# A change to a kernel

A Trainium2 kernel in raw Bass. Each change is traced through the code before it is run; then its result is given, and at the end why.

## The kernel

This version passes the check below. Parts that the changes do not touch are left out, as marked.

~~~python
from contextlib import ExitStack
import numpy as np
import concourse.bass as bass
from concourse import mybir
from concourse.alu_op_type import AluOpType as ALU
ACT = mybir.ActivationFunctionType
AX = mybir.AxisListType
# ... lines 8 to 13 stand in the diff
GB = 4
G = B // GB
G_PAIRS = G // 2
W = GB * P
LN_EPS = 1e-5
def allocator(nc, ctx, tag):
# ... lines 20 to 24 left out
    def sb(name, shape, dt=F32):
        return ctx.enter_context(nc.sbuf_tensor(f"{tag}_{name}", shape, dt))
    def ps(name, shape, dt=F32):
        return ctx.enter_context(nc.psum_tensor(f"{tag}_{name}", shape, dt))
    def sem(name):
        held.append(nc.alloc_semaphore(f"{tag}_{name}"))
        return held[-1]
    return sb, ps, sem
class Norm:
    UNROLL = 8
    def __init__(self, sb, sem):
# ... lines 36 to 78 left out
        ins = nc.vector.tensor_scalar(out4[:, b, :], X[:, n, :], norm.mean[:, bass.ds(n, 1)], norm.rstd[:, bass.ds(n, 1)],
                                      ALU.subtract, ALU.mult)
# ... lines 81 to 83 left out
class Chain:
    def __init__(self, eng, sem, base=0, done=0):
        self.eng, self.sem, self.base, self.done = eng, sem, base, done
# ... lines 87 to 90 left out
def laplacian(nc, sh, w, S):
    with ExitStack() as ctx:
        sb, ps, sem = allocator(nc, ctx, "lap")
# ... lines 94 to 96 left out
        cols = sb("cols", [P, 6])
# ... lines 98 to 105 left out
        block = ctx.enter_context(nc.Block())
        @block.sync
        def _(sp):
            sp.dma_start(adj[:, :], w["adj"]).then_inc(loaded, 16)
        @block.gpsimd
        def _(pool):
            pool.memset(ones[:, :], 1.0).then_inc(ones_ok, 1)
        @block.tensor
        def _(pe):
            pe.wait_ge(loaded, 16)
            pe.wait_ge(ones_ok, 1)
            nc.tensor.matmul(p[:, 0:1], adj[:, :], ones[:, :], start=True, stop=True).then_inc(sums_mm, 1)
            for n in range(2):
                pe.wait_ge(steps, (12, 14)[n])
                nc.tensor.transpose(p[:, 0:P], work[:, :], sh.ident[:, :]).then_inc(turn_mm, 1)
        @block.scalar
        def _(act):
            act.wait_ge(steps, 7)
            nc.scalar.activation(root, degree, ACT.Sqrt).then_inc(root_ok, 1)
# ... lines 125 to 148 left out
def tridiagonal(nc, sh, S, G, tri):
    with ExitStack() as ctx:
        sb, ps, sem = allocator(nc, ctx, "tri")
        below = sb("below", [P, P])
        before = sb("before", [P, P])
        after = sb("after", [P, P])
# ... lines 155 to 192 left out
        block = ctx.enter_context(nc.Block())
        @block.gpsimd
        def _(pool):
            for m in (below, before, after, ones):
                pool.memset(m[:, :], 1.0).then_inc(masks, 1)
            pool.wait_ge(masks, 4)
            pool.affine_select(out=below[:, :], in_=below[:, :], compare_op=ALU.is_gt, fill=0.0, base=0,
                               pattern=[[-1, P]], channel_multiplier=1).then_inc(masks, 1)
            pool.affine_select(out=before[:, :], in_=before[:, :], compare_op=ALU.is_equal, fill=0.0, base=-1,
                               pattern=[[-1, P]], channel_multiplier=1).then_inc(masks, 1)
            pool.affine_select(out=after[:, :], in_=after[:, :], compare_op=ALU.is_equal, fill=0.0, base=1,
                               pattern=[[-1, P]], channel_multiplier=1).then_inc(masks, 1)
        @block.scalar
        def _(act):
            with act.Fori(0, P - 2) as k:
                act.wait_ge(norm_mm, k + 1)
                nc.scalar.activation(nrm[:, :], p_n[:, 0:1], ACT.Sqrt).then_inc(norm_ok, 1)
                act.wait_ge(v_mm, k + 1)
                nc.scalar.copy(v_row[:, :], p_v[:, 0:P]).then_inc(v_ok, 1)
# ... lines 212 to 227 left out
        def _(dve):
# ... lines 229 to 233 left out
            with dve.Fori(0, P - 2) as k:
# ... lines 235 to 238 left out
                nc.vector.tensor_scalar(sgn2[:, :], p_s[:, 1:2], 0.0, 2.0, ALU.is_ge, ALU.mult).then_inc(hs, 1)
# ... lines 240 to 287 left out
def eigenvalues(nc, sh, tri, scaled, lam):
    PARTS, ROUNDS, UNROLL = 64, 2, 8
    POINTS = PARTS - 1
# ... lines 291 to 293 left out
    with ExitStack() as ctx:
        sb, ps, sem = allocator(nc, ctx, "eval")
# ... lines 296 to 307 left out
        count = sb("count", [P, POINTS])
# ... lines 309 to 320 left out
        block = ctx.enter_context(nc.Block())
        @block.gpsimd
        def _(pool):
            exact = dict(allow_small_or_imprecise_dtypes=True)
            pool.iota(kk[:, :], pattern=[[1, POINTS]], base=1, channel_multiplier=0, **exact).then_inc(iota_ok, 1)
            pool.iota(kk_all[:, :], pattern=[[1, POINTS]], base=1, channel_multiplier=POINTS, **exact).then_inc(iota_ok, 1)
            pool.iota(j[:, :], pattern=[[0, 1]], base=0, channel_multiplier=1, **exact).then_inc(iota_ok, 1)
            pool.iota(j_row[:, :], pattern=[[1, P]], base=0, channel_multiplier=0, **exact).then_inc(iota_ok, 1)
            pool.memset(ones[:, :], 1.0).then_inc(iota_ok, 1)
        @block.tensor
        def _(pe):
            pe.wait_ge(iota_ok, 5)
            pe.wait_ge(found_ok, 1)
            nc.tensor.matmul(p_found[:, 0:1], found[:, :], ones[:, :], start=True, stop=True).then_inc(found_mm, 1)
# ... lines 335 to 398 left out
        sb, ps, sem = allocator(nc, ctx, "evec")
# ... lines 400 to 436 left out
        block = ctx.enter_context(nc.Block())
        @block.gpsimd
        def _(pool):
            pool.iota(rev[:, :], pattern=[[-1, P]], base=P, channel_multiplier=0,
                      allow_small_or_imprecise_dtypes=True).then_inc(iota_ok, 1)
            pool.partition_all_reduce(lmax[:, :], lam[:, :], P, bass.bass_isa.ReduceOp.absmax).then_inc(lam_max, 1)
        @block.scalar
        def _(act):
            act.wait_ge(sq_ok, 1)
            nc.scalar.activation(s2[:, :], s1[:, :], ACT.Sqrt).then_inc(root_ok, 1)
# ... lines 447 to 527 left out
def back_and_refine(nc, sh, S, G, Y, U, UT):
    NEAR = 4e-6
    with ExitStack() as ctx:
        sb, ps, sem = allocator(nc, ctx, "ref")
# ... lines 532 to 539 left out
        E = sb("E", [P, P])
        ones = sb("ones", [P, P])
        cols = sb("cols", [P, 3])
# ... lines 543 to 547 left out
        block = ctx.enter_context(nc.Block())
        @block.gpsimd
        def _(pool):
            pool.memset(ones[:, :], 1.0).then_inc(ones_ok, 1)
# ... lines 552 to 608 left out
def l0_gnn(nc, sh, w):
    X = sh.X
    with ExitStack() as ctx:
        sb, ps, sem = allocator(nc, ctx, "l0g")
        U = sb("U", [P, P])
        UT = sb("UT", [P, P])
        with ExitStack() as inner:
            sbi, _, _ = allocator(nc, inner, "eig")
# ... lines 617 to 630 left out
        b1 = sb("b1", [P, 1])
        b2 = sb("b2", [P, P])
# ... lines 633 to 650 left out
        block = ctx.enter_context(nc.Block())
        @block.sync
        def _(sp):
            sp.dma_start(w1[:, :], w["L0_gnn_W1"]).then_inc(loaded, 16)
            sp.dma_start(w2[:, :], w["L0_gnn_W2"]).then_inc(loaded, 16)
            sp.dma_start(b1[:, :], w["L0_gnn_b1"].rearrange("(p a) -> p a", a=1)).then_inc(loaded, 16)
            sp.dma_start(b2[:, :], w["L0_gnn_b2"].partition_broadcast(P)).then_inc(loaded, 16)
# ... lines 658 to 677 left out
        def _(act):
            norm_deviation(nc, act, norm, sh)
            act.wait_ge(loaded, 16 * 4)
            with act.Fori(0, G_PAIRS) as i:
                for s in range(2):
                    g = i * 2 + s
                    act.wait_ge(agg_mm, g + 1)
                    nc.scalar.copy(agg[:, s, :], p_a[:, s, :]).then_inc(agg_ok, 1)
                for s in range(2):
                    g = i * 2 + s
                    act.wait_ge(h_mm, g + 1)
                    nc.scalar.activation(h[:, s, :], p_h[:, s, :], ACT.Relu, bias=b1[:, :]).then_inc(h_ok, 1)
# ... lines 690 to 709 left out
def l1_gnn(nc, sh, w):
    H = w["L1_gnn_W1"].shape[0]
    C = H // P
    X = sh.X
    with ExitStack() as ctx:
        sb, ps, sem = allocator(nc, ctx, "l1g")
# ... lines 716 to 766 left out
        y_ok = sem("y_ok")
        y_mm = sem("y_mm")
        x_ok = sem("x_ok")
        block = ctx.enter_context(nc.Block())
        @block.sync
        def _(sp):
            sp.dma_start(adj[:, :], w["adj"]).then_inc(loaded, 16)
            sp.dma_start(w1n[:, :, :], w["L1_gnn_W1"].rearrange("(c p) d -> p c d", p=P)).then_inc(loaded, 16)
            sp.dma_start(w2n[:, :], w["L1_gnn_W2"]).then_inc(loaded, 16)
            for k, name in enumerate(("b1", "g1", "be1")):
                sp.dma_start(vec1[:, k, :], w["L1_gnn_" + name].rearrange("(c p) -> p c", p=P)).then_inc(loaded, 16)
            for k, name in enumerate(("b2", "g2", "be2")):
                sp.dma_start(vec2[:, k:k + 1], w["L1_gnn_" + name].rearrange("(p a) -> p a", a=1)).then_inc(loaded, 16)
        @block.gpsimd
        def _(pool):
            pool.memset(ones[:, :], 1.0).then_inc(ones_ok, 1)
# ... lines 783 to 892 left out
        def _(pe):
# ... lines 894 to 928 left out
            with pe.Fori(0, G // 2) as i:
                for s in range(2):
                    g = i * 2 + s
                    pe.wait_ge(y_ok, g + 1)
# ... lines 933 to 936 left out
                    ins.then_inc(y_mm, 1)
SLOPE = 0.2
def l2_gnn(nc, sh, w):
    HEADS, DH = w["L2_gnn_a"].shape
    E = w["L2_gnn_src"].shape[0]
# ... lines 942 to 945 left out
    X = sh.X
    assert T * E <= 512 and U * E <= 512 and T * BH <= 512
    with ExitStack() as ctx:
        sb, ps, sem = allocator(nc, ctx, "l2g")
# ... lines 950 to 996 left out
        p_y = ps("p_y", [P, 2, 512])
# ... lines 998 to 1019 left out
        y_mm = sem("y_mm")
        y_ok = sem("y_ok")
        o_mm = sem("o_mm")
        x_ok = sem("x_ok")
        block = ctx.enter_context(nc.Block())
        LOADS = 8
        @block.sync
        def _(sp):
            sp.dma_start(adj[:, :], w["adj"]).then_inc(loaded, 16)
            for k, name in enumerate(("W_lin", "W_val", "W_out")):
                sp.dma_start(wn[:, k, :], w["L2_gnn_" + name]).then_inc(loaded, 16)
            sp.dma_start(a_b[:, :], w["L2_gnn_a"].rearrange("h d -> (h d)").partition_broadcast(P)).then_inc(loaded, 16)
            sp.dma_start(ends_i[:, 0, :], w["L2_gnn_src"].rearrange("(t p) -> p t", p=P)).then_inc(loaded, 16)
            sp.dma_start(ends_i[:, 1, :], w["L2_gnn_dst"].rearrange("(t p) -> p t", p=P)).then_inc(loaded, 16)
            sp.dma_start(src_ri[:, :], w["L2_gnn_src"].partition_broadcast(P)).then_inc(loaded, 16)
        @block.gpsimd
        def _(pool):
            small = dict(allow_small_or_imprecise_dtypes=True)
            pool.iota(order[:, :], pattern=[[P, T]], base=0, channel_multiplier=1, **small).then_inc(iota_ok, 1)
            pool.iota(place_r[:, :], pattern=[[1, E]], base=0, channel_multiplier=0, **small).then_inc(iota_ok, 1)
            pool.iota(node[:, :], pattern=[[0, 1]], base=0, channel_multiplier=1, **small).then_inc(iota_ok, 1)
            pool.iota(node_r[:, :], pattern=[[1, P]], base=0, channel_multiplier=0, **small).then_inc(iota_ok, 1)
            pool.memset(tiny[:, :], 1e-8).then_inc(iota_ok, 1)
        @block.vector
        def _(dve):
# ... lines 1045 to 1085 left out
            nc.vector.scalar_tensor_tensor(out=last[:, :], in0=upto[:, :], scalar=-1.0, in1=order[:, :],
                                           op0=ALU.add, op1=ALU.is_equal).then_inc(pre, 1)
# ... lines 1088 to 1094 left out
            nc.vector.tensor_copy(wT[:, :, :], p_y[:, 1, 0:3 * P].rearrange("p (k n) -> p k n", k=3)).then_inc(pre, 1)
# ... lines 1096 to 1127 left out
            nc.vector.tensor_copy(top_e[:, :, :], p_y[:, 1, 0:T * BH].rearrange("p (t k) -> p t k", t=T)).then_inc(soft, 1)
# ... lines 1129 to 1154 left out
        def _(act):
# ... lines 1156 to 1158 left out
            with act.Fori(0, G // 2) as i:
                for s in range(2):
                    g = i * 2 + s
                    act.wait_ge(turn_mm, g + 1)
                    nc.scalar.copy(xt[:, s, :], p_y[:, s, :]).then_inc(xt_ok, 1)
# ... lines 1164 to 1175 left out
            with act.Fori(0, G // 2) as i:
                for s in range(2):
                    g = i * 2 + s
                    act.wait_ge(y_mm, g + 1)
                    nc.scalar.copy(yT[:, s, :], p_y[:, s, :]).then_inc(y_ok, 1)
        @block.tensor
        def _(pe):
# ... lines 1183 to 1248 left out
            with pe.Fori(0, G // 2) as i:
# ... lines 1250 to 1257 left out
                for s in range(2):
                    g = i * 2 + s
                    pe.wait_ge(av_ok, g + 1)
                    for b in range(GB):
                        for t in range(T):
                            ins = nc.tensor.matmul(p_y[:, s, bass.ts(b, P)], av[:, s, t, bass.ts(b, P)], src_e[:, t, :],
                                                   start=t == 0, stop=t == T - 1)
                    ins.then_inc(y_mm, 1)
                for s in range(2):
                    g = i * 2 + s
                    pe.wait_ge(y_ok, g + 1)
# ... lines 1269 to 1273 left out
def l2_scores(nc, sh, w):
    M, K = w["L2_ffn_att_src"].shape
# ... lines 1276 to 1286 stand in the diff
        sb, ps, sem = allocator(nc, ctx, "l2s")
        norm = Norm(sb, sem)
# ... lines 1289 to 1298 left out
        z_own = sb("z_own", [P, B, M])
        sums = sb("sums", [P, B, MSG])
# ... lines 1301 to 1311 stand in the diff
        g_dst = sb("g_dst", [P, 2, TB, DST])
        z = sb("z", [P, 2, TB, M])
        msg = sb("msg", [P, 2, TB, MSG])
        row1 = sb("row1", [P, 2, TB, P])
        graph1 = sb("graph1", [P, 2, TB, B])
        wide = sb("wide", [P, 2, B, MSG])
        p_t = ps("p_t", [P, 2, 512])
        p_h = ps("p_h", [P, 2, 512])
        p_sum = ps("p_sum", [P, 3, 512])
# ... lines 1321 to 1327 stand in the diff
        xt_ok = sem("xt_ok")
        h_mm = sem("h_mm")
        h_ok = sem("h_ok")
        own_seq = sem("own_seq")
# ... lines 1332 to 1341 stand in the diff
        rows_in = [sem("rows_in_0"), sem("rows_in_1")]
        z_seq = sem("z_seq")
# ... lines 1344 to 1346 left out
        tile_mm = sem("tile_mm")
        all_mm = sem("all_mm")
# ... lines 1349 to 1425 stand in the diff
            sp.dma_start(wg[:, :], w["L2_ffn_W_gat"]).then_inc(loaded, 16)
            sp.dma_start(att[:, 0, :], w["L2_ffn_att_src"].rearrange("m k -> (m k)").partition_broadcast(P)).then_inc(loaded, 16)
            sp.dma_start(att[:, 1, :], w["L2_ffn_att_dst"].rearrange("m k -> (m k)").partition_broadcast(P)).then_inc(loaded, 16)
            for k, name in enumerate(("b_gat", "ln_gamma", "ln_beta")):
                sp.dma_start(affine[:, k, :], w["L2_ffn_" + name].partition_broadcast(P)).then_inc(loaded, 16)
            sp.wait_ge(own_seq, 8)
            sp.dma_start(table_src.rearrange("(b n) f -> n b f", n=P), own[:, :, :]).then_inc(tables_ok, 16)
            sp.dma_start(table_dst.rearrange("(b n) f -> n b f", n=P), dst_row[:, :, :]).then_inc(tables_ok, 16)
            sp.wait_ge(tables_ok, 32)
        @block.gpsimd
        def _(pool):
            pool.iota(col_r[:, :], pattern=[[1, P]], base=0, channel_multiplier=0, **small).then_inc(iota_ok, 1)
            pool.wait_ge(own_seq, 3)
            pool.partition_all_reduce(bound[:, :], top[:, :], P, bass.bass_isa.ReduceOp.max).then_inc(top_ok, 1)
            pool.wait_ge(tables_ok, 32)
            turns = pool.value_load(pairs[0:1, 0:1], min_val=1, max_val=L // (2 * TB))
            def gather(j, s):
                pool.wait_ge(idx_ok, j + 1)
                pool.sem_inc(idx_seen, 1)
                for k in range(TB):
                    pool.indirect_dma_start(out=g_src[:, s, k, :], out_offset=None, in_=table_src,
                                            in_offset=bass.IndirectOffsetOnAxis(ap=idx[:, s, 0, k:k + 1], axis=0))\
# ... lines 1448 to 1456 left out
            for s in range(2):
                pool.wait_ge(rows_in[s], (turns + 1) * (2 * TB * 16))
                pool.sem_inc(idx_seen, 1)
        @block.vector
        def _(dve):
# ... lines 1462 to 1501 left out
            dve.wait_ge(own_exp, 1)
            nc.vector.tensor_tensor(feats.rearrange("p b (m k) -> p b m k", m=M), feats.rearrange("p b (m k) -> p b m k", m=M),
# ... lines 1504 to 1513 stand in the diff
                    dve.wait_ge(idx_ok, j + 1)
                    nc.vector.tensor_tensor(row1[:, s, :, :], col.broadcast_to([P, TB, P]),
                                            idx[:, s, 2, :].unsqueeze(2).broadcast_to([P, TB, P]), ALU.is_equal)
                elif part == 1:
                    nc.vector.tensor_tensor(graph1[:, s, :, :], col[:, :, 0:B].broadcast_to([P, TB, B]),
                                            idx[:, s, 3, :].unsqueeze(2).broadcast_to([P, TB, B]), ALU.is_equal)
                    dve.wait_ge(rows_in[s], fills * (2 * TB * 16))
                    nc.vector.tensor_tensor(z[:, s, :, :], g_src[:, s, :, F:MSG], g_dst[:, s, :, 0:M], ALU.add).then_inc(z_seq, 1)
                elif part == 2:
# ... lines 1523 to 1525 left out
                elif part == 3:
# ... lines 1527 to 1529 left out
                else:
                    dve.wait_ge(w_ok, j + 1)
                    nc.vector.tensor_tensor(msg[:, s, :, 0:F].rearrange("p t (m k) -> p t m k", m=M),
                                            g_src[:, s, :, 0:F].rearrange("p t (m k) -> p t m k", m=M),
                                            msg[:, s, :, F:MSG].unsqueeze(3).broadcast_to([P, TB, M, K]), ALU.mult).then_inc(msg_ok, 1)
            PARTS = {2: 0, 3: 1, 4: 2, 5: 3, 7: 4}
            def widen(j, s, fills_next):
                dve.wait_ge(msg_ok, j + 1)
                for k in range(TB):
                    dve.wait_ge(tile_mm, j * TB + k + 1)
# ... lines 1540 to 1549 left out
            turns = dve.value_load(pairs[0:1, 0:1], min_val=1, max_val=L // (2 * TB))
# ... lines 1551 to 1596 left out
            nc.vector.tensor_scalar(sh.scores[:, :, :], sh.scores[:, :, :], 1.0 / M, None, ALU.mult).then_inc(end_seq, 1)
            dve.wait_ge(end_seq, 16)
        @block.scalar
        def _(act):
# ... lines 1601 to 1614 left out
            turns = act.value_load(pairs[0:1, 0:1], min_val=1, max_val=L // (2 * TB))
            def weights(j, s):
# ... lines 1617 to 1625 left out
        def _(pe):
# ... lines 1627 to 1648 left out
            turns = pe.value_load(pairs[0:1, 0:1], min_val=1, max_val=L // (2 * TB))
            with pe.Fori(0, turns) as i:
                for s in range(2):
                    for t in range(TB):
                        pe.wait_ge(wide_ok, (i * 2 + s) * TB + t + 1)
# ... lines 1654 to 1667 left out
    X = sh.X
    with ExitStack() as ctx:
        sb, ps, sem = allocator(nc, ctx, "l3g")
# ... lines 1671 to 1705 left out
        block = ctx.enter_context(nc.Block())
        @block.sync
        def _(sp):
            sp.dma_start(adj[:, :], w["adj"]).then_inc(loaded, 16)
            sp.dma_start(w1[:, :], w["L3_gnn_W1"]).then_inc(loaded, 16)
            sp.dma_start(w2[:, :, :], w["L3_gnn_W2"].rearrange("(c p) n -> p c n", p=P)).then_inc(loaded, 16)
            sp.dma_start(w3[:, :, :], w["L3_gnn_W3"].rearrange("(c p) n -> p c n", p=P)).then_inc(loaded, 16)
# ... lines 1713 to 1798 left out
class Gate:
    def __init__(self, sb, sem, nb, E):
        self.nb, self.E = nb, E
# ... lines 1802 to 1813 left out
        self.seq = sem("gate_seq")
        self.gap_ok = sem("gate_gap_ok")
        self.ratio_ok = sem("gate_ratio_ok")
    def wide(self, v):
        return v.unsqueeze(2).broadcast_to([P, self.nb, self.E])
CHOOSE_STEPS = 4
def choose(nc, dve, gate, L, top, one, rev, base):
    nc.vector.tensor_reduce(top, L, AX.X, ALU.max).then_inc(gate.seq, 1)
    dve.wait_ge(gate.seq, base + 1)
    nc.vector.tensor_tensor(one, L, gate.wide(top), ALU.is_ge).then_inc(gate.seq, 1)
    dve.wait_ge(gate.seq, base + 2)
    nc.vector.tensor_tensor(gate.cand[:, :, :], one, rev, ALU.mult).then_inc(gate.seq, 1)
    dve.wait_ge(gate.seq, base + 3)
    nc.vector.tensor_reduce(gate.rank[:, :], gate.cand[:, :, :], AX.X, ALU.max).then_inc(gate.seq, 1)
    dve.wait_ge(gate.seq, base + 4)
    return nc.vector.tensor_tensor(one, gate.cand[:, :, :], gate.wide(gate.rank[:, :]), ALU.is_equal)
def gate_top2(nc, dve, gate, L, rev, w):
    one, two = gate.first[:, :, :], gate.second[:, :, :]
    c = CHOOSE_STEPS
    choose(nc, dve, gate, L, gate.m1[:, :], one, rev, 0).then_inc(gate.seq, 1)
    dve.wait_ge(gate.seq, c + 1)
    nc.vector.scalar_tensor_tensor(out=gate.rest[:, :, :], in0=one, scalar=-BIG, in1=L, op0=ALU.mult,
                                   op1=ALU.add).then_inc(gate.seq, 1)
    dve.wait_ge(gate.seq, c + 2)
    choose(nc, dve, gate, gate.rest[:, :, :], gate.m2[:, :], two, rev, c + 2).then_inc(gate.seq, 1)
    nc.vector.tensor_tensor(gate.gap[:, :], gate.m2[:, :], gate.m1[:, :], ALU.subtract).then_inc(gate.gap_ok, 1)
    dve.wait_ge(gate.ratio_ok, 1)
    nc.vector.tensor_scalar(gate.den[:, :], gate.ratio[:, :], 1.0, None, ALU.add).then_inc(gate.seq, 1)
    dve.wait_ge(gate.seq, 2 * c + 4)
    nc.vector.reciprocal(gate.w1[:, :], gate.den[:, :]).then_inc(gate.seq, 1)
    dve.wait_ge(gate.seq, 2 * c + 5)
    nc.vector.tensor_tensor(gate.w2[:, :], gate.w1[:, :], gate.ratio[:, :], ALU.mult)
    nc.vector.tensor_tensor(one, one, gate.wide(gate.w1[:, :]), ALU.mult).then_inc(gate.seq, 1)
    dve.wait_ge(gate.seq, 2 * c + 6)
    nc.vector.tensor_tensor(two, two, gate.wide(gate.w2[:, :]), ALU.mult).then_inc(gate.seq, 1)
    dve.wait_ge(gate.seq, 2 * c + 7)
# ... lines 1850 to 1853 left out
class Bias:
    def __init__(self, sb, ps, sem, E, p_turn, p_sum):
        self.E = E
        self.nb = P // E
        self.wide = sb("bias_wide", [P, self.nb, P])
        self.turned = sb("bias_turned", [P, B // self.nb, P])
        self.p_turn, self.p_sum = p_turn, p_sum
        self.loaded = sem("bias_loaded")
        self.blocked = sem("bias_blocked")
        self.turn_mm = sem("bias_turn_mm")
        self.turn_ok = sem("bias_turn_ok")
        self.sum_mm = sem("bias_sum_mm")
        self.sum_ok = sem("bias_sum_ok")
def bias_load(nc, sp, bias, b2):
    for r in range(bias.nb):
        sp.dma_start(bias.wide[r * bias.E:(r + 1) * bias.E, :, :],
                     b2.unsqueeze(1).broadcast_to([bias.E, bias.nb, P])).then_inc(bias.loaded, 16)
def bias_block(nc, pool, bias):
# ... lines 1872 to 1876 left out
    pool.affine_select(out=v, in_=v, compare_op=ALU.is_ge, fill=0.0, base=bias.E - 1,
                       pattern=[[bias.E, bias.nb], [0, P]], channel_multiplier=-1).then_inc(bias.blocked, 1)
def bias_tensor(nc, pe, bias, weights, ident):
    flat = weights.rearrange("p b e -> p (b e)")
    for k in range(B // bias.nb):
        ins = nc.tensor.transpose(bias.p_turn[:, bass.ts(k, P)], flat[:, bass.ts(k, P)], ident)
# ... lines 1883 to 1886 left out
    for k in range(B // bias.nb):
        for q in range(bias.nb // GB):
            if n >= 2:
                pe.wait_ge(bias.sum_ok, n - 1)
            nc.tensor.matmul(bias.p_sum[:, n % 2, :], bias.turned[:, k, :], bias.wide[:, bass.ts(q, GB), :],
                             start=True, stop=True).then_inc(bias.sum_mm, 1)
            n += 1
def bias_vector(nc, dve, bias, X):
    dve.wait_ge(bias.turn_mm, 1)
    K = B // bias.nb
    nc.vector.tensor_copy(bias.turned[:, :, :], bias.p_turn[:, 0:K * P].rearrange("p (k n) -> p k n", k=K)).then_inc(bias.turn_ok, 1)
    for n in range(G):
        dve.wait_ge(bias.sum_mm, n + 1)
# ... lines 1900 to 1906 stand in the diff
    X = sh.X
    with ExitStack() as ctx:
        sb, ps, sem = allocator(nc, ctx, tag)
# ... lines 1910 to 1920 left out
        weights = sb("weights", [P, B, E])
        p_h = ps("p_h", [P, 4, 512])
        p_y = ps("p_y", [P, 2, 512])
        p_t = ps("p_t", [P, 2, 512])
        bias = Bias(sb, ps, sem, E, p_t[:, 0, :], p_y)
# ... lines 1926 to 1937 left out
        gate_ok = sem("gate_ok")
        h_mm = sem("h_mm")
# ... lines 1940 to 1945 stand in the diff
            dev2 = sb("dev2", [P, B])
            ratio = sb("ratio", [P, B])
            var1 = sb("var1", [P, B])
        if scores is None:
            wr = sb("wr", [P, E])
            brb = sb("brb", [P, E])
        else:
            logits = scores
        loads = 3 + (2 if gains is not None else 0) + (2 if scores is None else 0)
        block = ctx.enter_context(nc.Block())
        @block.sync
        def _(sp):
            sp.dma_start(w1[:, :, :], W1.rearrange("e d h -> d e h")).then_inc(loaded, 16)
            sp.dma_start(w2[:, :, :, :].rearrange("p e c n -> p (e c) n"),
                         W2.rearrange("e (c p) n -> p (e c) n", p=P)).then_inc(loaded, 16)
            sp.dma_start(b1c[:, :, :].rearrange("p e c -> p (e c)"),
                         b1.rearrange("e (c p) -> p (e c)", p=P)).then_inc(loaded, 16)
            if gains is not None:
                sp.dma_start(gT[:, :], gains.rearrange("e d -> d e")).then_inc(loaded, 16)
                sp.dma_start(sT[:, :], shifts.rearrange("e d -> d e")).then_inc(loaded, 16)
            if scores is None:
                sp.dma_start(wr[:, :], Wr).then_inc(loaded, 16)
                sp.dma_start(brb[:, :], br.partition_broadcast(P)).then_inc(loaded, 16)
            bias_load(nc, sp, bias, b2)
        @block.gpsimd
        def _(pool):
# ... lines 1972 to 1977 stand in the diff
            norm_inverse(nc, dve, norm)
            dve.wait_ge(loaded, 16 * loads)
            if gains is not None:
# ... lines 1981 to 2001 left out
            if scores is None:
                dve.wait_ge(logit_ok, G)
                if gains is not None:
                    nc.vector.tensor_tensor(logits[:, :, :], logits[:, :, :], gate.wide(dev2[:, :]),
# ... lines 2006 to 2009 left out
                dve.wait_ge(logit_ok, G + (2 if gains is not None else 1))
            gate_top2(nc, dve, gate, logits[:, :, :], rev[:, :, :], weights[:, :, :]).then_inc(gate_ok, 1)
            bias_vector(nc, dve, bias, X)
# ... lines 2013 to 2028 stand in the diff
            if gains is not None:
                act.wait_ge(again_ok, 2)
                nc.scalar.activation(dev2[:, :], var1[:, :], ACT.Sqrt, bias=sh.eps[:, :]).then_inc(dev2_ok, 1)
            with act.Fori(0, G // 2) as i:
# ... lines 2033 to 2037 left out
                if scores is None:
                    for s in range(2):
                        g = i * 2 + s
                        act.wait_ge(logit_mm, g + 1)
                        nc.scalar.copy(logits[:, bass.ts(g, GB), :],
                                       p_y[:, s, 0:GB * E].rearrange("p (b e) -> p b e", b=GB)).then_inc(logit_ok, 1)
            gate_ratio(nc, act, gate)
            act.sem_inc(h_ok, H_BANKS)
            with act.Fori(0, G) as g:
                for e in range(E):
                    act.wait_ge(y_mm, g * E + e + 1)
                    for c in range(C):
                        k = (e * C + c) % H_BANKS
                        act.wait_ge(h_mm, g * E * C + e * C + c + 1)
                        nc.scalar.activation(h[:, e % H_BUFFERS, c, :], p_h[:, k, :], ACT.Gelu,
                                             bias=b1c[:, e, c:c + 1]).then_inc(h_ok, 1)
        @block.tensor
        def _(pe):
# ... lines 2056 to 2083 left out
            pe.sem_inc(y_mm, H_BUFFERS)
# ... lines 2085 to 2090 left out
            def rows(g, e):
                pe.wait_ge(h_ok, g * E * C + (e + 1) * C + H_BANKS)
                pe.wait_ge(y_ok, g * E + e + 1)
# ... lines 2094 to 2097 left out
                ins.then_inc(y_mm, 1)
# ... lines 2099 to 2108 left out
def gate_top1(nc, dve, gate, L, p_l, bg, rev, w, g):
    base = g * GATE1_STEPS
    one = gate.first[:, :, :]
    nc.vector.tensor_tensor(L, p_l, bg, ALU.add).then_inc(gate.seq, 1)
    dve.wait_ge(gate.seq, base + 1)
    choose(nc, dve, gate, L, gate.m1[:, :], one, rev, base + 1).then_inc(gate.seq, 1)
    nc.vector.tensor_tensor(gate.rest[:, :, :], L, gate.wide(gate.m1[:, :]), ALU.subtract).then_inc(gate.gap_ok, 1)
    dve.wait_ge(gate.ratio_ok, g + 1)
    nc.vector.tensor_reduce(gate.den[:, :], gate.second[:, :, :], AX.X, ALU.add).then_inc(gate.seq, 1)
    dve.wait_ge(gate.seq, base + 7)
    nc.vector.reciprocal(gate.w1[:, :], gate.den[:, :]).then_inc(gate.seq, 1)
    dve.wait_ge(gate.seq, base + 8)
    nc.vector.tensor_tensor(w, one, gate.wide(gate.w1[:, :]), ALU.mult).then_inc(gate.seq, 1)
    dve.wait_ge(gate.seq, base + 9)
# ... lines 2123 to 2125 left out
def l0_ffn(nc, sh, w):
    E, H, _ = w["L0_ffn_Wd"].shape
# ... lines 2128 to 2130 left out
    Y_BANKS, H_BUFFERS = 2, 2
    X = sh.X
    with ExitStack() as ctx:
        sb, ps, sem = allocator(nc, ctx, "l0f")
# ... lines 2135 to 2146 left out
        weights = sb("weights", [P, B, E])
# ... lines 2148 to 2151 left out
        p_y = ps("p_y", [P, Y_BANKS, 512])
        bias = Bias(sb, ps, sem, E, p_l, p_y)
# ... lines 2154 to 2161 left out
        y_mm = sem("y_mm")
        y_free = sem("y_free")
        sum_seq = sem("sum_seq")
        block = ctx.enter_context(nc.Block())
        @block.sync
        def _(sp):
            sp.dma_start(w1[:, :], w["L0_ffn_W1"]).then_inc(loaded, 16)
            sp.dma_start(wg[:, :, :], w["L0_ffn_Wg"].rearrange("(c p) e -> p c e", p=P)).then_inc(loaded, 16)
            sp.dma_start(b1c[:, :], w["L0_ffn_b1"].rearrange("(c p) -> p c", p=P)).then_inc(loaded, 16)
            sp.dma_start(bgb[:, :], w["L0_ffn_bg"].partition_broadcast(P)).then_inc(loaded, 16)
            for c in range(C):
                sp.dma_start(wd[:, c, :, :], w["L0_ffn_Wd"][:, c * P:(c + 1) * P, :].rearrange("e p n -> p e n"))\
                  .then_inc(loaded, 16)
            bias_load(nc, sp, bias, w["L0_ffn_bd"])
        @block.gpsimd
        def _(pool):
            pool.iota(rev[:, :, :], pattern=[[0, GB], [-1, E]], base=E, channel_multiplier=0,
                      allow_small_or_imprecise_dtypes=True).then_inc(rev_ok, 1)
            bias_block(nc, pool, bias)
        @block.vector
        def _(dve):
# ... lines 2183 to 2192 left out
            dve.sem_inc(y_free, Y_BANKS)
# ... lines 2194 to 2197 left out
            def gather(g, b):
                n = g * GB + b
                for half in range(2):
                    k = g * ROUNDS + 2 * b + half
                    dve.wait_ge(y_mm, k + 1 + H_BUFFERS * ROUNDS)
# ... lines 2203 to 2207 left out
                    dve.wait_ge(y_free, k + 1 + Y_BANKS)
# ... lines 2209 to 2227 left out
        def _(act):
            norm_deviation(nc, act, norm, sh)
            with act.Fori(0, G // 2) as i:
                for s in range(2):
                    g = i * 2 + s
                    act.wait_ge(turn_mm, g + 1)
                    nc.scalar.copy(xT[:, g, :], p_y[:, s, :]).then_inc(xT_ok, 1)
            def gelus(g, s):
                act.wait_ge(y_mm, (g + 1) * ROUNDS)
# ... lines 2237 to 2245 left out
        def _(pe):
# ... lines 2247 to 2257 left out
            pe.sem_inc(y_mm, H_BUFFERS * ROUNDS)
# ... lines 2259 to 2272 left out
            def rows(g, s, b):
                for half in range(2):
                    pe.wait_ge(y_free, g * ROUNDS + 2 * b + half + 1)
                    for c in range(C):
                        ins = nc.tensor.matmul(p_y[:, half, :], h[:, s, c, bass.ts(b, P)],
                                               wd[:, c, half * HALF:(half + 1) * HALF, :], start=c == 0, stop=c == C - 1)
                    ins.then_inc(y_mm, 1)
# ... lines 2280 to 2293 left out
            group(G - 1, 1, True)
            pe.wait_ge(sum_seq, 2 * ROUNDS * G)
# ... lines 2296 to 2302 stand in the diff
STAGES = {"L0_gnn": l0_gnn, "L0_ffn": l0_ffn, "L1_gnn": l1_gnn, "L1_ffn": l1_ffn, "L2_gnn": l2_gnn, "L2_ffn": l2_ffn, "L3_gnn": l3_gnn, "L3_ffn": l3_ffn}
class Shared:
    pass
def program(nc, w, out, stages=None):
    with ExitStack() as ctx:
        def sb(name, shape):
            return ctx.enter_context(nc.sbuf_tensor(f"all_{name}", shape, F32))
        sh = Shared()
        sh.X = sb("X", [P, B, P])
        sh.ident = sb("ident", [P, P])
# ... lines 2313 to 2332 stand in the diff
        def _(pool):
            pool.memset(sh.eps[:, :], LN_EPS)
            pool.memset(sh.zeros[:, :], 0.0)
            pool.memset(sh.ident[:, :], 0.0).then_inc(zeroed, 1)
            pool.wait_ge(zeroed, 1)
            pool.affine_select(out=sh.ident[:, :], in_=sh.ident[:, :], compare_op=ALU.not_equal, fill=1.0, base=0,
                               pattern=[[-1, P]], channel_multiplier=1).then_inc(made, 1)
            pool.wait_ge(made, 1)
def end(nc, sh, out):
    with ExitStack() as ctx:
        sb, ps, sem = allocator(nc, ctx, "end")
        x_out = sem("x_out")
        block = ctx.enter_context(nc.Block())
        @block.sync
        def _(sp):
            sp.dma_start(out.rearrange("b n d -> n b d"), sh.X[:, :, :]).then_inc(x_out, 16)
            sp.wait_ge(x_out, 16)
INPUTS = ['x', 'adj', 'L0_gnn_W1', 'L0_gnn_b1', 'L0_gnn_W2', 'L0_gnn_b2', 'L0_ffn_W1', 'L0_ffn_b1', 'L0_ffn_Wg',
          'L0_ffn_bg', 'L0_ffn_Wd', 'L0_ffn_bd', 'L1_gnn_W1', 'L1_gnn_b1', 'L1_gnn_g1', 'L1_gnn_be1', 'L1_gnn_W2',
          'L1_gnn_b2', 'L1_gnn_g2', 'L1_gnn_be2', 'L1_ffn_Wr', 'L1_ffn_br', 'L1_ffn_ln_g', 'L1_ffn_ln_b', 'L1_ffn_W1',
# ... lines 2353 to 2369 left out
~~~

## The check

Each version is built for the chip and then run in the instruction-level simulator with its race detector on. The run must end, and the outputs must be finite and agree with the reference within bounds. A version can fail by a data race, a semaphore race, a deadlock, NaN or inf, wrong values, a read of memory that it has not written, or a refusal by the build. The simulator fills memory that was never written with NaN and refuses most reads of bytes that still belong to an earlier tile.

## Change 1, to the kernel above

~~~diff
--- before.py
+++ after.py
@@ -8,6 +8,7 @@
 F32 = mybir.dt.float32
 BF16 = mybir.dt.bfloat16
 I32 = mybir.dt.int32
+I16 = mybir.dt.int16
 U32 = mybir.dt.uint32
 P = 128
 B = 64
@@ -1276,11 +1277,9 @@
     F = M * K
     MSG = F + M
     DST = 2 * M
-    EDGES = w["L2_ffn_edge_index"].shape[1]
-    L = EDGES // P
-    NODES = B * P
+    L = list_length(w)
     SHIFT = P.bit_length() - 1
-    TB = 8
+    pairs = sh.pairs
     BANKS = [(0, 24), (24, 24), (48, 16)]
     X = sh.X
     with ExitStack() as ctx:
@@ -1301,11 +1300,6 @@
         mean = sb("mean", [P, B])
         var = sb("var", [P, B])
         dev = sb("dev", [P, B])
-        src = sb("src", [P, L + 2 * TB], I32)
-        dst = sb("dst", [P, L + 2 * TB], I32)
-        count = sb("count", [P, 1])
-        longest = sb("longest", [P, 1])
-        pairs = sb("pairs", [P, 1], I32)
         col_r = sb("col_r", [P, P])
         idx = sb("idx", [P, 2, 4, TB], I32)
         g_src = sb("g_src", [P, 2, TB, MSG])
@@ -1321,7 +1315,6 @@
         table_src = nc.dram_tensor("table_src", (NODES, MSG), F32, kind="Internal").ap()
         table_dst = nc.dram_tensor("table_dst", (NODES, DST), F32, kind="Internal").ap()
         loaded = sem("loaded")
-        edges_in = sem("edges_in")
         iota_ok = sem("iota_ok")
         xn_ok = sem("xn_ok")
         turn_mm = sem("turn_mm")
@@ -1332,10 +1325,6 @@
         top_ok = sem("top_ok")
         tables_ok = sem("tables_ok")
         own_exp = sem("own_exp")
-        list_seq = sem("list_seq")
-        moved = sem("moved")
-        longest_ok = sem("longest_ok")
-        pairs_ok = sem("pairs_ok")
         idx_seq = sem("idx_seq")
         idx_ok = sem("idx_ok")
         idx_seen = sem("idx_seen")
@@ -1349,77 +1338,6 @@
         end_seq = sem("end_seq")
         dev_ok = sem("dev_ok")
         small = dict(allow_small_or_imprecise_dtypes=True)
-        with ExitStack() as inner:
-            def sbi(name, shape, dt=F32):
-                return inner.enter_context(nc.sbuf_tensor(f"l2s_{name}", shape, dt))
-            away = sbi("away", [P, 2, L])
-            step = sbi("step", [P, L], I32)
-            dist = sbi("dist", [P, 2, L], I32)
-            block = inner.enter_context(nc.Block())
-            @block.sync
-            def _(sp):
-                e = w["L2_ffn_edge_index"].rearrange("k (p t) -> k p t", p=P)
-                sp.dma_start(src[:, 0:L], e[0]).then_inc(edges_in, 16)
-                sp.dma_start(dst[:, 0:L], e[1]).then_inc(edges_in, 16)
-            @block.gpsimd
-            def _(pool):
-                pool.wait_ge(list_seq, 3)
-                pool.partition_all_reduce(longest[:, :], count[:, :], P, bass.bass_isa.ReduceOp.max).then_inc(longest_ok, 1)
-            @block.vector
-            def _(dve):
-                dve.wait_ge(edges_in, 32)
-                nc.vector.tensor_scalar(src[:, 0:L], src[:, 0:L], NODES - 1, None, ALU.min)
-                nc.vector.tensor_scalar(away[:, 0, :], dst[:, 0:L], NODES, None, ALU.is_ge).then_inc(list_seq, 1)
-                dve.wait_ge(list_seq, 1)
-                nc.vector.tensor_tensor_scan(away[:, 1, :], away[:, 0, :], away[:, 0, :], 0.0, ALU.add,
-                                             ALU.bypass).then_inc(list_seq, 1)
-                dve.wait_ge(list_seq, 2)
-                nc.vector.tensor_scalar(count[:, :], away[:, 1, L - 1:L], -1.0, float(L), ALU.mult, ALU.add).then_inc(list_seq, 1)
-                nc.vector.tensor_scalar(away[:, 0, :], away[:, 0, :], -1.0, 1.0, ALU.mult, ALU.add).then_inc(list_seq, 1)
-                dve.wait_ge(list_seq, 4)
-                nc.vector.tensor_tensor(dist[:, 0, :], away[:, 0, :], away[:, 1, :], ALU.mult).then_inc(list_seq, 1)
-                n = 5
-                dve.wait_ge(list_seq, n)
-                bit, now = 1, 0
-                while bit < L:
-                    nc.vector.tensor_scalar(step[:, :], dist[:, now, :], bit, None, ALU.bitwise_and).then_inc(list_seq, 1)
-                    n += 1
-                    dve.wait_ge(list_seq, n)
-                    nc.vector.scalar_tensor_tensor(out=dist[:, 1 - now, :], in0=step[:, :], scalar=0, in1=dist[:, now, :],
-                                                   op0=ALU.is_equal, op1=ALU.mult).then_inc(list_seq, 1)
-                    n += 1
-                    dve.wait_ge(list_seq, n)
-                    nc.vector.copy_predicated(dist[:, 1 - now, 0:L - bit], step[:, bit:L], dist[:, now, bit:L])
-                    nc.vector.copy_predicated(src[:, 0:L - bit], step[:, bit:L], src[:, bit:L])
-                    nc.vector.copy_predicated(dst[:, 0:L - bit], step[:, bit:L], dst[:, bit:L]).then_inc(list_seq, 1)
-                    n += 1
-                    dve.wait_ge(list_seq, n)
-                    bit, now = 2 * bit, 1 - now
-                nc.vector.memset(src[:, L:L + 2 * TB], 0)
-                nc.vector.memset(dst[:, L:L + 2 * TB], NODES)
-                nc.vector.tensor_scalar(away[:, 0, :], away[:, 1, :], 0.0, None, ALU.mult).then_inc(list_seq, 1)
-                n += 1
-                dve.wait_ge(list_seq, n)
-                nc.vector.tensor_scalar(away[:, 0, :], away[:, 0, :], 1.0, None, ALU.add).then_inc(list_seq, 1)
-                n += 1
-                dve.wait_ge(list_seq, n)
-                nc.vector.tensor_tensor_scan(away[:, 1, :], away[:, 0, :], away[:, 0, :], 0.0, ALU.add,
-                                             ALU.bypass).then_inc(list_seq, 1)
-                n += 1
-                dve.wait_ge(list_seq, n)
-                nc.vector.tensor_scalar(away[:, 0, :], away[:, 1, :], count[:, 0:1], float(NODES), ALU.is_gt,
-                                        ALU.mult).then_inc(list_seq, 1)
-                n += 1
-                dve.wait_ge(list_seq, n)
-                nc.vector.tensor_tensor(dst[:, 0:L], dst[:, 0:L], away[:, 0, :], ALU.max).then_inc(list_seq, 1)
-                n += 1
-                dve.wait_ge(longest_ok, 1)
-                nc.vector.tensor_scalar(pairs[:, :], longest[:, :], 1.0, float(2 * TB - 1), ALU.max, ALU.add).then_inc(list_seq, 1)
-                n += 1
-                dve.wait_ge(list_seq, n)
-                nc.vector.tensor_scalar(pairs[:, :], pairs[:, :], (2 * TB).bit_length() - 1, None,
-                                        ALU.arith_shift_right).then_inc(pairs_ok, 1)
-                dve.wait_ge(pairs_ok, 1)
         block = ctx.enter_context(nc.Block())
         @block.sync
         def _(sp):
@@ -1504,10 +1422,13 @@
                                     head(own[:, :, F:MSG]), ALU.mult).then_inc(own_seq, 1)
             def indices(j, s):
                 cols = bass.ds(j * TB, TB)
-                nc.vector.tensor_copy(idx[:, s, 0, :], src[:, cols])
-                nc.vector.tensor_scalar(idx[:, s, 2, :], dst[:, cols], P - 1, None, ALU.bitwise_and)
-                nc.vector.tensor_scalar(idx[:, s, 3, :], dst[:, cols], SHIFT, None, ALU.arith_shift_right)
-                nc.vector.tensor_scalar(idx[:, s, 1, :], dst[:, cols], NODES - 1, None, ALU.min).then_inc(idx_ok, 1)
+                word = sh.edges[:, cols]
+                nc.vector.tensor_scalar(idx[:, s, 0, :], word, SRC_MASK, None, ALU.bitwise_and)
+                nc.vector.tensor_scalar(idx[:, s, 3, :], word, 16 + SHIFT, None, ALU.arith_shift_right)
+                nc.vector.tensor_scalar(idx[:, s, 1, :], word, 16, None, ALU.arith_shift_right).then_inc(idx_seq, 1)
+                dve.wait_ge(idx_seq, j + 1)
+                nc.vector.tensor_scalar(idx[:, s, 2, :], idx[:, s, 1, :], P - 1, None, ALU.bitwise_and)
+                nc.vector.tensor_scalar(idx[:, s, 1, :], idx[:, s, 1, :], NODES - 1, None, ALU.min).then_inc(idx_ok, 1)
             def message(j, s, fills, part):
                 col = col_r[:, :].unsqueeze(1)
                 if part == 0:
@@ -1900,7 +1821,87 @@
         xg = X[:, bass.ts(n, GB), :]
         nc.vector.tensor_tensor(xg, xg, bias.p_sum[:, n % 2, :].rearrange("p (b d) -> p b d", b=GB),
                                 ALU.add).then_inc(bias.sum_ok, 1)
-def experts_top2(nc, sh, w, tag, W1, b1, W2, b2, Wr=None, br=None, gains=None, shifts=None, scores=None):
+TB = 8
+NODES = B * P
+SRC_MASK = 2 ** 16 - 1
+def list_length(w):
+    return w["L2_ffn_edge_index"].shape[1] // P
+def edge_ends(sh):
+    return sh.edges[:, :].bitcast(I16).rearrange("p (t k) -> p t k", k=2)
+class Lists:
+    def __init__(self, sb, sem, sh, L):
+        self.sh, self.L = sh, L
+        self.step = sb("list_step", [P, L], I16)
+        self.dist = sb("list_dist", [P, 2, L], I16)
+        self.count = sb("list_count", [P, 1])
+        self.longest = sb("list_longest", [P, 1])
+        self.seq = sem("list_seq")
+        self.longest_ok = sem("longest_ok")
+        self.STEPS = (L - 1).bit_length()
+        self.TURNS = 2 + (self.STEPS + 1) // 2
+    def lengths(self, nc, pool):
+        pool.wait_ge(self.seq, 3)
+        pool.partition_all_reduce(self.longest[:, :], self.count[:, :], P, bass.bass_isa.ReduceOp.max)\
+            .then_inc(self.longest_ok, 1)
+    def part(self, nc, dve, turn, e):
+        L, step, dist, edges = self.L, self.step, self.dist, self.sh.edges
+        dst = edge_ends(self.sh)[:, :, 1]
+        if turn == 0:
+            self.begin(nc, dve, e, step, dist, dst[:, 0:L])
+        elif turn < self.TURNS - 1:
+            k = 2 * (turn - 1) + e // 3
+            if e >= 6 or k >= self.STEPS:
+                return
+            bit, now, base = 1 << k, k % 2, 5 + 3 * k
+            dve.wait_ge(self.seq, base + e % 3)
+            if e % 3 == 0:
+                nc.vector.tensor_scalar(step[:, :], dist[:, now, :], bit, None, ALU.bitwise_and).then_inc(self.seq, 1)
+            elif e % 3 == 1:
+                nc.vector.scalar_tensor_tensor(out=dist[:, 1 - now, :], in0=step[:, :], scalar=0, in1=dist[:, now, :],
+                                               op0=ALU.is_equal, op1=ALU.mult).then_inc(self.seq, 1)
+                nc.vector.copy_predicated(edges[:, 0:L - bit], step[:, bit:L], edges[:, bit:L])
+            else:
+                nc.vector.copy_predicated(dist[:, 1 - now, 0:L - bit], step[:, bit:L], dist[:, now, bit:L]).then_inc(self.seq, 1)
+        else:
+            self.end(nc, dve, e, step, dist, dst)
+    def begin(self, nc, dve, e, step, dist, dst):
+        L = self.L
+        if e == 0:
+            nc.vector.tensor_scalar(step[:, :], dst, float(NODES), None, ALU.is_ge).then_inc(self.seq, 1)
+        elif e == 1:
+            dve.wait_ge(self.seq, 1)
+            nc.vector.tensor_tensor_scan(dist[:, 1, :], step[:, :], step[:, :], 0.0, ALU.add, ALU.bypass).then_inc(self.seq, 1)
+        elif e == 2:
+            dve.wait_ge(self.seq, 2)
+            nc.vector.tensor_scalar(self.count[:, :], dist[:, 1, L - 1:L], -1.0, float(L), ALU.mult, ALU.add).then_inc(self.seq, 1)
+            nc.vector.tensor_scalar(step[:, :], step[:, :], -1.0, 1.0, ALU.mult, ALU.add).then_inc(self.seq, 1)
+        elif e == 3:
+            dve.wait_ge(self.seq, 4)
+            nc.vector.tensor_tensor(dist[:, 0, :], step[:, :], dist[:, 1, :], ALU.mult).then_inc(self.seq, 1)
+    def end(self, nc, dve, e, step, dist, dst):
+        L, base = self.L, 5 + 3 * self.STEPS
+        if e < 6:
+            dve.wait_ge(self.seq, base + e)
+        if e == 0:
+            nc.vector.memset(step[:, :], 1).then_inc(self.seq, 1)
+        elif e == 1:
+            nc.vector.tensor_tensor_scan(dist[:, 0, :], step[:, :], step[:, :], 0.0, ALU.add, ALU.bypass).then_inc(self.seq, 1)
+        elif e == 2:
+            nc.vector.tensor_scalar(step[:, :], dist[:, 0, :], self.count[:, 0:1], float(NODES), ALU.is_gt,
+                                    ALU.mult).then_inc(self.seq, 1)
+        elif e == 3:
+            nc.vector.memset(edge_ends(self.sh)[:, L:L + 2 * TB, 0], 0)
+            nc.vector.memset(dst[:, L:L + 2 * TB], NODES)
+            nc.vector.tensor_tensor(dst[:, 0:L], dst[:, 0:L], step[:, :], ALU.max).then_inc(self.seq, 1)
+        elif e == 4:
+            dve.wait_ge(self.longest_ok, 1)
+            nc.vector.tensor_scalar(self.sh.pairs[:, :], self.longest[:, :], 1.0, float(2 * TB - 1), ALU.max,
+                                    ALU.add).then_inc(self.seq, 1)
+        elif e == 5:
+            nc.vector.tensor_scalar(self.sh.pairs[:, :], self.sh.pairs[:, :], (2 * TB).bit_length() - 1, None,
+                                    ALU.arith_shift_right).then_inc(self.seq, 1)
+            dve.wait_ge(self.seq, base + 6)
+def experts_top2(nc, sh, w, tag, W1, b1, W2, b2, Wr=None, br=None, gains=None, shifts=None, scores=None, shorten=False):
     E, _, H = W1.shape
     H_BANKS, Y_BANKS, H_BUFFERS = 4, 2, 2
     C = H // P
@@ -1940,6 +1941,7 @@
         h_ok = sem("h_ok")
         y_mm = sem("y_mm")
         y_ok = sem("y_ok")
+        lists = Lists(sb, sem, sh, list_length(w)) if shorten else None
         if gains is not None:
             gT = sb("gT", [P, E])
             sT = sb("sT", [P, E])
@@ -1972,6 +1974,8 @@
             pool.iota(rev[:, :, :], pattern=[[0, B], [-1, E]], base=E, channel_multiplier=0,
                       allow_small_or_imprecise_dtypes=True).then_inc(rev_ok, 1)
             bias_block(nc, pool, bias)
+            if shorten:
+                lists.lengths(nc, pool)
         @block.vector
         def _(dve):
             norm_statistics(nc, dve, norm, X)
@@ -2013,16 +2017,23 @@
             dve.wait_ge(bias.sum_ok, G)
             dve.wait_ge(gate_ok, 1)
             dve.sem_inc(y_ok, Y_BANKS)
-            with dve.Fori(0, G) as g:
+            def take(g, e):
+                dve.wait_ge(y_mm, g * E + e + 1 + H_BUFFERS)
+                for c in range(GB):
+                    n = g * GB + c
+                    ins = nc.vector.scalar_tensor_tensor(out=X[:, n, :], in0=p_y[:, e % Y_BANKS, bass.ts(c, P)],
+                                                         scalar=weights[:, n, e:e + 1], in1=X[:, n, :],
+                                                         op0=ALU.mult, op1=ALU.add)
+                ins.then_inc(y_ok, 1)
+                dve.wait_ge(y_ok, g * E + e + 1 + Y_BANKS)
+            turns = lists.TURNS if shorten else 0
+            for g in range(turns):
                 for e in range(E):
-                    dve.wait_ge(y_mm, g * E + e + 1 + H_BUFFERS)
-                    for c in range(GB):
-                        n = g * GB + c
-                        ins = nc.vector.scalar_tensor_tensor(out=X[:, n, :], in0=p_y[:, e % Y_BANKS, bass.ts(c, P)],
-                                                             scalar=weights[:, n, e:e + 1], in1=X[:, n, :],
-                                                             op0=ALU.mult, op1=ALU.add)
-                    ins.then_inc(y_ok, 1)
-                    dve.wait_ge(y_ok, g * E + e + 1 + Y_BANKS)
+                    take(g, e)
+                    lists.part(nc, dve, g, e)
+            with dve.Fori(turns, G) as g:
+                for e in range(E):
+                    take(g, e)
         @block.scalar
         def _(act):
             norm_deviation(nc, act, norm, sh)
@@ -2296,7 +2307,7 @@
             bias_tensor(nc, pe, bias, weights, sh.ident[:, :])
 def l1_ffn(nc, sh, w):
     experts_top2(nc, sh, w, "l1f", w["L1_ffn_W1"], w["L1_ffn_b1"], w["L1_ffn_W2"], w["L1_ffn_b2"],
-                 Wr=w["L1_ffn_Wr"], br=w["L1_ffn_br"], gains=w["L1_ffn_ln_g"], shifts=w["L1_ffn_ln_b"])
+                 Wr=w["L1_ffn_Wr"], br=w["L1_ffn_br"], gains=w["L1_ffn_ln_g"], shifts=w["L1_ffn_ln_b"], shorten=True)
 def l3_ffn(nc, sh, w):
     experts_top2(nc, sh, w, "l3f", w["L3_ffn_W1"], w["L3_ffn_b1"], w["L3_ffn_W2"], w["L3_ffn_b2"],
                  Wr=w["L3_ffn_Wg"], br=w["L3_ffn_bg"])
@@ -2313,20 +2324,36 @@
         sh.eps = sb("eps", [P, 1])
         sh.zeros = sb("zeros", [P, P])
         sh.scores = sb("scores", [P, B, w["L2_ffn_W1"].shape[0]])
+        sh.edges = ctx.enter_context(nc.sbuf_tensor("all_edges", [P, list_length(w) + 2 * TB], I32))
+        sh.pairs = ctx.enter_context(nc.sbuf_tensor("all_pairs", [P, 1], I32))
         ctx.enter_context(nc.allow_non_contiguous_dma(reason="small vectors"))
         begin(nc, sh, w)
         for name in stages or STAGES:
             STAGES[name](nc, sh, w)
         end(nc, sh, out)
 def begin(nc, sh, w):
+    L = list_length(w)
     with ExitStack() as ctx:
         sb, ps, sem = allocator(nc, ctx, "begin")
+        wide = sb("wide", [P, 2, L], I32)
         x_in = sem("x_in")
+        ends_in = [sem("sources_in"), sem("destinations_in")]
+        packed = sem("packed")
         zeroed = sem("zeroed")
         made = sem("made")
         block = ctx.enter_context(nc.Block())
+        @block.vector
+        def _(dve):
+            edges = edge_ends(sh)
+            for k, most in enumerate((NODES - 1, NODES)):
+                dve.wait_ge(ends_in[k], 16)
+                nc.vector.tensor_scalar(edges[:, 0:L, k], wide[:, k, :], float(most), None, ALU.min).then_inc(packed, 1)
+            dve.wait_ge(packed, 2)
         @block.sync
         def _(sp):
+            e = w["L2_ffn_edge_index"].rearrange("k (p t) -> k p t", p=P)
+            for k in range(2):
+                sp.dma_start(wide[:, k, :], e[k]).then_inc(ends_in[k], 16)
             sp.dma_start(sh.X[:, :, :], w["x"].rearrange("b n d -> n b d")).then_inc(x_in, 16)
             sp.wait_ge(x_in, 16)
         @block.gpsimd
~~~

### Trace

1. Hunks in order.
 - The `I16` dtype is added.
 - `l2_scores` takes `L = list_length(w)` and `pairs = sh.pairs`, and uses the module's `TB` and `NODES`.
 - It loses `src`, `dst`, `count`, `longest`, its own `pairs`, five semaphores and the whole list-shortening block.
 - `indices` unpacks 32-bit words of `sh.edges` and uses `idx_seq`.
 - Class `Lists` does the shortening in int16, with semaphores `list_seq` and `longest_ok`.
 - `experts_top2` gets `shorten`, a pool call, and an unrolled prefix of its expert loop.
 - `l1_ffn` sets `shorten=True`.
 - `program` allocates `sh.edges` [P, L+16] I32 and `sh.pairs`.
 - `begin` loads the edge list and packs it.

2. Who writes `sh.edges` first? In `begin`, two loads go to `wide[:, k, :]`, each with its own semaphore `ends_in[k]`, waited at 16. Separate semaphores avoid the case the Trainium skill's DMA page describes, where two transfers in flight fill one count. The `min` then writes `edges[:, 0:L, k]`, int16 slot k of each word. Slot 0 is the low half (source, at most 8191) and slot 1 the high half (destination, at most 8192). Both fit int16. `dve.wait_ge(packed, 2)` closes the writes before the block ends. Words L to L+15 remain unwritten for now.

3. Counts of `list_seq` in turn 0.
 - e=0: the `is_ge` raises it to 1.
 - e=1: waits 1, the scan raises it to 2.
 - e=2: waits 2, `count` raises it to 3 and the flip of `step` to 4.
 - e=3: waits 4, the product into `dist[:, 0, :]` raises it to 5.

 The pool waits 3. Could 3 be met without `count`? The third increment is attached to `count`, and the flip follows it on the same FIFO engine, so 3 means `count` is written.

4. Middle turns, k=0: `base` = 5.
 - e=0 waits 5; `bitwise_and` raises to 6.
 - e=1 waits 6; the product into `dist[:, 1]` raises to 7; the edge `copy_predicated` carries no increment.
 - e=2 waits 7; the `dist` copy raises to 8.

 For k=1, `base` is 8 and e=3, 4, 5 wait 8, 9, 10. With k=2 at turn 2, e=0 waits 11, which k=1's last copy supplies. The counts agree for any k. With an odd number of steps, `k >= self.STEPS` returns in the last middle turn without changing the count.

5. Is the uncounted edge copy ordered before the next edge access? The later `dist` copy on the same vector queue carries the increment to `base + 3`, and the next round waits for it. The vector queue is strict FIFO by the tensor page, so the edge copy, issued earlier, is finished then. Rewriting `step` at the next e%3==0 is behind the same wait. `dist[:, 1 - now, :]`, overwritten in round k, was last read by round k-1's copy, also behind that wait.

6. End turn: `base` = 5 + 3·STEPS, exactly where the last round leaves the count. The steps e=0 to e=5 wait base to base+5 and each increments once. e=3 has two memsets before the counted `max`; they write the tail's low and high halves, so the formerly unwritten sixteen words are filled with 0 and 8192. e=4 also waits `longest_ok`, which the pool gives after count 3, and the pool waits for nothing that e=4 holds back. The last wait, base+6, closes `pairs`.

7. Does each e value exist? The middle turns need e up to 5. L1's E is a weight shape not printed. `e >= 6: return` shows a loop with more slots intended; with a smaller E the counts would stall. The printed lines do not decide it.

8. The split loop: `for g in range(turns)` calls `take(g, e)` with the same wait numbers as before, then `dve.Fori(turns, G)` goes on from there. For g=0, e=0 it waits `y_mm` ≥ 1 + H_BUFFERS, as before. TURNS is 2 + ceil(STEPS/2); even 12 steps give 8, below G = 16. Without `shorten`, turns is 0 and the loop is the old one. The tensor engine may be delayed by the added vector work but waits on nothing new.

9. Values in int16: flags 0 and 1, running counts up to L, bits below L, and 8192. All fit if L is below 32768. Scans fold in fp32 by the vector page, and small integers are exact, so the int16 output of the scan keeps its values. Whether the builder objects to that output dtype, the Trainium skill does not say.

10. The packed move: `copy_predicated(edges[:, 0:L - bit], step[:, bit:L], edges[:, bit:L])` moves I32 words. A word is destination·65536 + source, up to 2^29. The vector page says integers are converted to fp32 and are exact only below 2^24. Would a word such as 5000·65536 + 4097 lose low bits of its source? It would if the predicated copy converts on the way; with equal source and destination dtypes a move may instead keep bits. Formerly every moved value was at most a few thousand or 8192, so the old code is no evidence. The skill does not say which way this copy goes. The suspicion stays open, and it would show as wrong values. The mask is now int16 against 32-bit data; no stated rule settles that either. The overlapping in-place form, with source above destination, had been used on `src` and `dst`.

11. Unpacking in `indices`. `SRC_MASK` and shifts act in raw-bit mode, exact on the 32-bit lane. Low 16 bits give the source; shift by 23 gives the graph, 8192 >> 7 = 64 for padding, which matches no column of 0 to 63; shift by 16 gives the destination. `idx[:, s, 1, :]` is written with an `idx_seq` increment and waited at j+1 before the two reads: j=0 waits 1, j=1 waits 2. The `& 127` reads row 1 and the `min`, next in the queue, overwrites it in place, with no wait between them. `idx_ok` on the last instruction covers all four rows. `idx_seq` was already declared; any use in omitted lines is not visible.

12. The removed block's waits: `list_seq`, `moved`, `longest_ok`, `pairs_ok` and `edges_in` appear in no remaining printed line of `l2_scores`. The `value_load` of `pairs` on each engine now reads bytes written in L1's stage, a block earlier. Column bounds are unchanged at L+16.

13. Space: `sh.edges` is four bytes per list column throughout, and L1's stage adds six per column; the total there cannot be formed. `l2_scores` shrinks.

14. Weighing: every semaphore count traces through, and every new read has a writer and a closing wait. The riskiest new access is the in-place `copy_predicated` on `edges`, ordered by `dve.wait_ge(self.seq, base + e % 3)`. Its ordering is closed; its 32-bit exactness is open, with wrong values as the failure. The forecast is a pass, with wrong values as the main alternative and a build refusal behind it.

Verdict before the run: it passes the check (chance of passing: 68 in 100).

### Result

The version passed the check.

## Why change 1 passed

A near version failed with a semaphore race:

~~~text
SemaphoreRace: DVE (I-53) waits for semaphore $101 begin_edges_in >= 16, which can be met by SP (I-59) (incremented it to 16) and also by SP (I-60) (incremented it to 32): on hardware the wait may pass after either.
~~~

From that version to this one:

~~~diff
--- before.py
+++ after.py
@@ -2338,5 +2338,5 @@
         wide = sb("wide", [P, 2, L], I32)
         x_in = sem("x_in")
-        edges_in = sem("edges_in")
+        ends_in = [sem("sources_in"), sem("destinations_in")]
         packed = sem("packed")
         zeroed = sem("zeroed")
@@ -2347,5 +2347,5 @@
             edges = edge_ends(sh)
             for k, most in enumerate((NODES - 1, NODES)):
-                dve.wait_ge(edges_in, (k + 1) * 16)
+                dve.wait_ge(ends_in[k], 16)
                 nc.vector.tensor_scalar(edges[:, 0:L, k], wide[:, k, :], float(most), None, ALU.min).then_inc(packed, 1)
             dve.wait_ge(packed, 2)
@@ -2353,6 +2353,6 @@
         def _(sp):
             e = w["L2_ffn_edge_index"].rearrange("k (p t) -> k p t", p=P)
-            sp.dma_start(wide[:, 0, :], e[0]).then_inc(edges_in, 16)
-            sp.dma_start(wide[:, 1, :], e[1]).then_inc(edges_in, 16)
+            for k in range(2):
+                sp.dma_start(wide[:, k, :], e[k]).then_inc(ends_in[k], 16)
             sp.dma_start(sh.X[:, :, :], w["x"].rearrange("b n d -> n b d")).then_inc(x_in, 16)
             sp.wait_ge(x_in, 16)
~~~

The likeliest break is in `begin`: two loads into `wide` are in flight together, and the vector engine reads slice 0 while slice 1 may still be landing. `ends_in = [sem("sources_in"), sem("destinations_in")]` gives each load its own count, so `dve.wait_ge(ends_in[k], 16)` can be met only by the load that fills `wide[:, k, :]`.

In the near version both loads raise `edges_in`, and the first trip waits for (0 + 1) * 16 = 16. The message says that wait `can be met by SP (I-59) (incremented it to 16) and also by SP (I-60)`. By the code these are likely the loads of `e[0]` and `e[1]`. The second wait, 32, needs both loads and is not named.

The rule comes from the message, and the Trainium skill's DMA page supports it: completion is not FIFO per issuing engine, and engine completions of a later DMA can fill an earlier one's count, so one semaphore belongs to each in-flight slot. The `min` could then read `wide[:, 0, :]` before it has landed; not run on a chip. The removed code was safe with one shared semaphore because its only wait was `dve.wait_ge(edges_in, 32)`, the full total.

The trace in hindsight. The forecast was right. Step 2 decided it: separate semaphores and the in-flight rule, though step 14 ranked the predicated copy as riskier.

False: step 12, "a block earlier": `l2_gnn` stands between `l1_ffn` and `l2_ffn` in `STAGES`. Step 12 also lists `moved` among the removed block's waits: the removed lines only declare it, and no wait there names it. Step 10, "up to 2^29": the largest word is 8192·65536 + 8191 = 536,879,103, which is 2^29 + 8191.

The result settles, in this check only, step 10's doubt about moved words and int16 mask, step 9's scan dtype, and step 7's stall. Steps 7, 11 (other uses of `idx_seq`) and 13 rested on left-out lines or shapes.

To carry over. When two DMAs in flight raise one semaphore, check every wait below their combined total: it does not show which load has landed. Wait for the whole total, give each load its own semaphore, or order the later load after the wait or after the earlier load's full count.
